# A change to a kernel

A Trainium2 kernel in raw Bass. Each change is traced through the code before it is run; then its result is given, and at the end why.

## The inputs

From the reference program:

~~~python
kernel_name = 'mk_xattn_ffn_d4_seqx_r8_530e8c'
~~~

The reference program's inputs, by name, type and shape:

~~~text
x: float32 [4, 256, 256]
itok_BxS_13_99985: int32 [4, 256]
ctx_2048: float32 [4, 256, 256]
L0_ffn_w1: float32 [682, 256]
L0_ffn_w3: float32 [682, 256]
L0_ffn_w2: float32 [256, 682]
L1_xattn_w: float32 [256]
L1_xattn_u: float32 [256]
L1_ffn_gate_weight: float32 [64, 256]
L1_ffn_inv_mapping: int32 [8, 8]
L1_ffn_mask_up_W: float32 [8, 256, 8]
L1_ffn_gate_W: float32 [8, 176, 256]
L1_ffn_gate_qa: float32 [8, 8, 8, 256]
L1_ffn_gate_qb: float32 [8, 8, 176, 8]
L1_ffn_gate_scale: float32 [8, 176]
L1_ffn_up_W: float32 [8, 176, 256]
L1_ffn_up_qa: float32 [8, 8, 8, 256]
L1_ffn_up_qb: float32 [8, 8, 176, 8]
L1_ffn_up_scale: float32 [8, 176]
L1_ffn_down_W: float32 [8, 256, 176]
L1_ffn_down_qa: float32 [8, 8, 8, 176]
L1_ffn_down_qb: float32 [8, 8, 256, 8]
L1_ffn_down_scale: float32 [8, 256]
L1_ffn_sh_gate_W: float32 [352, 256]
L1_ffn_sh_up_W: float32 [352, 256]
L1_ffn_sh_down_W: float32 [256, 352]
L2_xattn_Wq: float32 [256, 256]
L2_xattn_bq: float32 [256]
L2_xattn_Wkv: float32 [256, 512]
L2_xattn_bkv: float32 [512]
L2_xattn_Wp: float32 [256, 256]
L2_xattn_bp: float32 [256]
L2_ffn_w1: float32 [704, 256]
L2_ffn_w2: float32 [704, 256]
L2_ffn_w3: float32 [256, 704]
L3_xattn_Wq: float32 [256, 256]
L3_xattn_Wg: float32 [256, 256]
L3_xattn_bg: float32 [256]
L3_xattn_Wkv: float32 [512, 256]
L3_xattn_Wo: float32 [256, 256]
L3_ffn_gate_w: float32 [1024, 256]
L3_ffn_up_w: float32 [1024, 256]
L3_ffn_down_w: float32 [256, 1024]
~~~

## The kernel

This version passes the check below. Parts that the changes do not touch are left out, as marked.

~~~python
from contextlib import ExitStack
import math
import concourse.bass as bass
from concourse import mybir
ALU = mybir.AluOpType
ACT = mybir.ActivationFunctionType
AX = mybir.AxisListType
F32 = mybir.dt.float32
BF16 = mybir.dt.bfloat16
I32 = mybir.dt.int32
P = 128
D = 256
KC = D // P
BATCH = 4
SEQ = 256
TOK = BATCH * SEQ
TT = TOK // P
HALF = 512
TH = TOK // HALF
TOKENS_PER_EXPERT = 12500 // 4
NF = 8
NK = 8
NR = 8
# ... lines 24 to 33 stand in the diff
MX_BLOCK = 32
MX_MAX = 448.0
LN_EPS = 1e-5
def chunks(n):
    return [(a, min(P, n - a)) for a in range(0, n, P)]
def build(nc, a, out, stop=None):
    H0 = a["L0_ffn_w1"].shape[0]
    H1 = a["L1_ffn_sh_gate_W"].shape[0]
    H2 = a["L2_ffn_w1"].shape[0]
    H3 = a["L3_ffn_gate_w"].shape[0]
    with ExitStack() as ctx:
        def sb(name, shape, dt=F32):
            return ctx.enter_context(nc.sbuf_tensor(name, shape, dt))
        def sem(name):
            return ctx.enter_context(nc.semaphore(name))
        ps = ctx.enter_context(nc.psum_tensor("ps", [P, 8, 512], F32))
        x_t = sb("x_t", [P, KC, TOK])
        xn_t = sb("xn_t", [P, KC, TOK])
# ... lines 52 to 57 left out
        ident = sb("ident", [P, P])
# ... lines 59 to 100 left out
        mu_t = c([D])
        rep = c([P])
        sc_rep = c([P])
        group_mask = c([NF])
# ... lines 105 to 109 left out
        gates_f = [c([TOK]) for _ in range(2)]
        moe_at = c.at / 256
# ... lines 112 to 121 stand in the diff
                  no=c([BATCH, SEQ]), e3=c([BATCH, SEQ]), e4=c([BATCH, SEQ]), num=c([BATCH, SEQ]),
                  den=c([BATCH, SEQ]))
        c = Cut(0)
# ... lines 125 to 132 stand in the diff
        k_s = c([HEADS, TOK], BF16)
        v_tok = c([TT, D], BF16)
# ... lines 135 to 142 left out
        att_small = dict(amax=c([TT * HEADS]), inv=c([TT * HEADS]), sq=c([TT, HEADS]), sk=c([TT * HEADS]),
# ... lines 144 to 154 left out
        att_pt = c2([4, TT, P], BF16)
# ... lines 156 to 189 left out
        dve_step, act_step, pool_step = sem("dve_step"), sem("act_step"), sem("pool_step")
        const_ready = sem("const_ready")
        load = {n: sem("load_" + n) for n in ("ctx", "x", "tid", "l0", "l1", "mu", "wku", "inv", "moe0", "moe1",
                                               "l2x", "l2", "l3x", "l3")}
        turned, evac_act, evac_dve = sem("turned"), sem("evac_act"), sem("evac_dve")
        weights_fixed = sem("weights_fixed")
        x_ready = sem("x_ready")
        ln_mean, ln_xc, ln_sq, ln_var, ln_sd, xn_ready = (sem(n) for n in (
            "ln_mean", "ln_xc", "ln_sq", "ln_var", "ln_sd", "xn_ready"))
        hid_ready, act_ready, gated, hid_used, y_ready = (sem(n) for n in (
            "hid_ready", "act_ready", "gated", "hid_used", "y_ready"))
        tern_part, tern_sum = sem("tern_part"), sem("tern_sum")
# ... lines 202 to 217 stand in the diff
        lx_kv, lx_min_r, lx_exp_r, lx_kf, lx_v, lx_sum, lx_bd = (sem(n) for n in (
            "lx_kv", "lx_min_r", "lx_exp_r", "lx_kf", "lx_v", "lx_sum", "lx_bd"))
        lx_qg, lx_qmin_r, lx_act, lx_qf, lx_att, lx_or = (sem(n) for n in (
            "lx_qg", "lx_qmin_r", "lx_act", "lx_qf", "lx_att", "lx_or"))
        xt_turned, xt_copied, xq_ready, xq_turned, xq_copied = (sem(n) for n in (
            "xt_turned", "xt_copied", "xq_ready", "xq_turned", "xq_copied"))
        m_gu, m_act, m_h, m_ht, m_htc, m_o, m_res = (sem(n) for n in (
            "m_gu", "m_act", "m_h", "m_ht", "m_htc", "m_o", "m_res"))
        stored = [sem("stored_even"), sem("stored_odd")]
        groups = []
        def turn_in(rows, nat, dst, wait, fixed):
# ... lines 229 to 235 left out
            for r0, ws in todo:
# ... lines 237 to 239 left out
                groups.append((turns, [(dst[:, :, r0:r0 + n], P, 0, 256, n)], wait, fixed))
# ... lines 241 to 288 left out
        def pe_turn(pe, name):
            for g in range(*marks[name]):
# ... lines 291 to 299 left out
                last.then_inc(turned, 1)
        def copy_out(eng, name, parity):
            for g in range(*marks[name]):
                if g % 2 != parity:
                    continue
                eng.wait_ge(turned, g + 1)
                for dst, m, col, step, n in groups[g][1]:
                    k = dst.shape[1]
                    src = ps[0:m, 6 + g % 2, col:col + k * step].rearrange("p (k n) -> p k n", k=k)[:, :, 0:n]
# ... lines 309 to 319 left out
        l0x = dict(name="l0x", n=4 * KC, rows=[P] * 4 * KC,
# ... lines 321 to 325 left out
        unit = 0
        halves = 0
        for s in (l0x, l0, l1, l2):
# ... lines 329 to 340 stand in the diff
        block = ctx.enter_context(nc.Block())
        @block.sync
        def _(sp):
            sp.dma_start(x_nat, a["x"].rearrange("b (c p) d -> p (b c) d", p=P)).then_inc(load["x"], 16)
            sp.dma_start(ctx_nat, a["ctx_2048"].rearrange("b (c p) d -> p (b c) d", p=P)).then_inc(load["ctx"], 16)
            sp.dma_start(tid, a["itok_BxS_13_99985"].rearrange("b s -> (b s)").partition_broadcast(P)
                         ).then_inc(load["tid"], 16)
            def rows_in(dst, src, s):
                full = src.shape[0] // P
                sp.dma_start(dst[:, 0:full, :], src[0:full * P, :].rearrange("(c p) d -> p c d", p=P)).then_inc(s, 16)
                if src.shape[0] % P:
                    sp.dma_start(dst[0:src.shape[0] % P, full, :], src[full * P:, :]).then_inc(s, 16)
            for w, n in zip(w_l0, ("L0_ffn_w1", "L0_ffn_w3", "L0_ffn_w2")):
                rows_in(w, a[n], load["l0"])
            for w, n in zip(w_l1, ("L1_ffn_sh_gate_W", "L1_ffn_sh_up_W", "L1_ffn_sh_down_W")):
                rows_in(w, a[n], load["l1"])
            sp.dma_start(gw_nat[0:NE, :], a["L1_ffn_gate_weight"]).then_inc(load["mu"], 16)
            for k in range(KC):
                sp.dma_start(mu_nat[:, k], a["L1_ffn_mask_up_W"][:, k * P:(k + 1) * P, :].rearrange("f p k -> p f k")
                             ).then_inc(load["mu"], 16)
            sp.dma_start(inv_row[0:NE], a["L1_ffn_inv_mapping"].rearrange("f k -> (f k)").partition_broadcast(NE)
                         ).then_inc(load["inv"], 16)
            def load_slot(f, s):
                b = slots[s]
                done = load[f"moe{s}"]
# ... lines 366 to 387 stand in the diff
            for n, d in (("L1_xattn_w", wk["w"]), ("L1_xattn_u", wk["u"])):
                sp.dma_start(d, a[n].rearrange("(k p) -> p k", p=P),
# ... lines 390 to 396 stand in the diff
                sp.dma_start(d, s.rearrange("(k p) n -> p k n", p=P)).then_inc(load["l2x"], 16)
            bkv = a["L2_xattn_bkv"]
            sp.dma_start(bq_row, a["L2_xattn_bq"].unsqueeze(0)).then_inc(load["l2x"], 16)
            sp.dma_start(bk_row, bkv[0:D].unsqueeze(0)).then_inc(load["l2x"], 16)
            sp.dma_start(att_small["bvp"], bkv[D:2 * D].rearrange("(k p) -> p k", p=P),
                             allow_slow_non_contiguous=True).then_inc(load["l2x"], 16)
            sp.dma_start(att_small["bpp"], a["L2_xattn_bp"].rearrange("(k p) -> p k", p=P),
                             allow_slow_non_contiguous=True).then_inc(load["l2x"], 16)
            sp.wait_ge(x_ready, 2 * LN["l2"] + 2)
            for w, n in zip(w_l2, ("L2_ffn_w1", "L2_ffn_w2", "L2_ffn_w3")):
                rows_in(w, a[n], load["l2"])
            for w, n in zip(lx_nat, ("L3_xattn_Wq", "L3_xattn_Wg", "L3_xattn_Wo", "L3_xattn_Wkv")):
                rows_in(w, a[n], load["l3x"])
            sp.dma_start(bg, a["L3_xattn_bg"].rearrange("(k p) -> p k", p=P),
                             allow_slow_non_contiguous=True).then_inc(load["l3x"], 16)
            sp.wait_ge(x_ready, 2 * LN["l3"] + 2)
# ... lines 413 to 415 left out
            for t in range(TT):
                sp.wait_ge(m_res, t + 1)
                sp.dma_start(rows[t], res[:, t % 2, :]).then_inc(stored[t % 2], 16)
            for s in stored:
                sp.wait_ge(s, 16 * TT // 2)
        @block.gpsimd
        def _(pool):
            made = 0
            def step(ins):
                nonlocal made
# ... lines 426 to 431 stand in the diff
            step(pool.affine_select(out=ident[:, :], in_=ones[:, :], compare_op=ALU.is_equal, fill=0.0, base=0,
                                    pattern=[[-1, P]], channel_multiplier=1))
            step(pool.tensor_copy(ident_b[:, :], ident[:, :]))
# ... lines 435 to 460 left out
            pool.sem_inc(const_ready, 1)
        @block.tensor
        def _(pe):
            def mm(o, l, r, start, stop):
                return pe.matmul(o, l, r, start=start, stop=stop)
# ... lines 466 to 483 left out
            def ffn(s):
                L = LN[s["name"]]
                for h in range(TH):
                    pe.wait_ge(xn_ready, 2 * L + h + 1)
                    def down(i):
# ... lines 489 to 511 left out
            def ternary(n):
                pe.wait_ge(tern_part, n)
                st = tern_s if n == 1 else tern_s2
                mm(ps[:, 4, 0:6], ones[:, :], st[:, 0:6], True, True).then_inc(tern_sum, 1)
# ... lines 516 to 539 left out
            for t in range(TT):
                last = pe.transpose(ps[0:NE, 1 + t // 4, (t % 4) * P:(t % 4 + 1) * P], rt["wd"][:, t, :], ident[:, :])
            last.then_inc(rt_wdt, 1)
            pe.wait_ge(rt_wdt_sb, 1)
            for t in range(TT):
                last = mm(ps[:, 3, t * NE:(t + 1) * NE], rt["wdT"][0:NE, t * P:(t + 1) * P], esel[0:NE, :], True, True)
            last.then_inc(rt_flat, 1)
            pe.wait_ge(rt_gt, 1)
            for t in range(TT):
# ... lines 549 to 639 stand in the diff
            pe.wait_ge(xn_ready, 2 * LN["l2x"] + 2)
            pe.wait_ge(load["l2x"], 16 * 7)
            for t in range(TT):
                for j, (src, w, row) in enumerate(((xn_t, wq2, bq_row), (ctx_t, wkv2, bk_row))):
# ... lines 644 to 647 left out
                    for k in range(KC):
                        mm(o, src[:, k, t * P:(t + 1) * P], w[:, k, 0:D], k == 0, False)
                    mm(o, ones[0:1, :], row, False, True).then_inc(pj_ready, 1)
# ... lines 651 to 658 left out
            for n in range(2 * HEADS):
                src = (q3, k3)[n // HEADS]
# ... lines 661 to 677 left out
            def scores(t, i):
                t, i = t + i // HEADS, i % HEADS
                for kh in range(2):
                    last = mm(ps[:, 2 * (i % 2) + kh, :], q_s[0:3 * HD, i, bass.ds(t * P, P)],
                              k_s[0:3 * HD, i, kh * 512:(kh + 1) * 512], True, True)
                last.then_inc(att_s, 1)
# ... lines 684 to 696 stand in the diff
                    last = mm(ps[:, 6, j * HD:(j + 1) * HD], att_pt[:, j % 4, k, :],
                              v_tok[:, k, j * HD:(j + 1) * HD], k == 0, k == TT - 1)
                if j == HEADS - 1:
                    last.then_inc(att_o, 1)
            def query_tile(t, final):
                for i in range(4, HEADS + 4):
                    if i < HEADS or not final:
                        pe.wait_ge(att_exp, t * HEADS + (i - 1))
                        scores(t, i)
                    values(t, i - 4)
                    if i - 2 < HEADS or not final:
# ... lines 708 to 710 left out
            pe.wait_ge(att_exp, 1)
            scores(0, 2)
            turn_probs(0, 0)
            pe.wait_ge(att_exp, 2)
# ... lines 715 to 719 left out
            pe.wait_ge(att_o_used, TT + 1)
# ... lines 721 to 831 left out
        def _(act):
# ... lines 833 to 842 left out
            def ffn(s, func, scale=None):
                for h in range(TH):
                    for i in range(s["n"]):
# ... lines 846 to 850 left out
                        act.activation(act_buf[0:r, u % 2, :], ps[0:r, 2 * (u % 2), :], func,
                                       scale=1.0 if scale is None else scale[0:r, :]).then_inc(act_ready, 1)
# ... lines 853 to 873 left out
            act.activation(rt["wdT"][0:NE, :].rearrange("p (a b) -> p a b", a=2), ps[0:NE, 1:3, :], ACT.Copy
                           ).then_inc(rt_wdt_sb, 1)
            act.wait_ge(exp_in, 10)
            act.activation(rt["fm"], rt["fm"], ACT.Exp).then_inc(exp_out, 1)
# ... lines 878 to 909 stand in the diff
                if n % 2 == 0:
                    act.wait_ge(head_turned, n + 1)
# ... lines 912 to 914 left out
                    act.activation(dst[0:3 * HD, n % HEADS, :], ps[0:3 * HD, n % 2, :].bitcast(BF16), ACT.Copy
                                   ).then_inc(head_copied, 1)
            def exponentials(t, i):
                act.wait_ge(att_bias, t * HEADS + (i + 1))
                if not (isinstance(t, int) and t * HEADS + i < 2):
                    act.wait_ge(att_round, t * HEADS + (i - 1))
                t, i = t + i // HEADS, i % HEADS
                act.activation(att_e[:, i % 2, :].rearrange("p (a b) -> p a b", a=2),
                               ps[:, 2 * (i % 2):2 * (i % 2) + 2, :], ACT.Exp,
                               bias=att_small["bias"][:, i % 2:i % 2 + 1],
# ... lines 925 to 934 stand in the diff
                        exponentials(t, i)
                    probs_copy(t, i - 2)
# ... lines 937 to 942 left out
            with act.Fori(0, TT - 1) as t:
# ... lines 944 to 969 left out
            for t in range(TT):
# ... lines 971 to 973 left out
                act.activation(h_act.rearrange("p (a b) -> p a b", a=2), ps[:, 0:2, :], ACT.Silu).then_inc(m_act, 1)
# ... lines 975 to 977 left out
                act.activation(hq_t.rearrange("p a b -> p (a b)").rearrange("p (a b) -> p a b", a=2), ps[:, 4:6, :],
                               ACT.Copy).then_inc(m_htc, 1)
        @block.vector
        def _(dve):
            made = 0
            def step(ins):
                nonlocal made
                made += 1
                ins.then_inc(dve_step, 1)
                dve.wait_ge(dve_step, made)
            TS, TTN, STT = dve.tensor_scalar, dve.tensor_tensor, dve.scalar_tensor_tensor
# ... lines 989 to 1001 left out
            def add_y(h, scalar=None):
                y = ps[:, 4:6, :]
                if scalar is None:
                    return TTN(x_t[:, :, tok(h)], y, x_t[:, :, tok(h)], ALU.add)
                return STT(x_t[:, :, tok(h)], y, scalar, x_t[:, :, tok(h)], ALU.mult, ALU.add)
            def ffn(s, gate, y_scale=None):
                for h in range(TH):
# ... lines 1009 to 1017 left out
                    add_y(h, y_scale).then_inc(x_ready, 1)
# ... lines 1019 to 1072 left out
            for k in range(KC):
# ... lines 1074 to 1090 left out
                dve.sem_inc(exp_in, 2)
# ... lines 1092 to 1094 left out
                dve.sem_inc(exp_in, 2)
# ... lines 1096 to 1110 left out
                TTN(xx, xx, W["num"], ALU.add).then_inc(x_ready, 1)
# ... lines 1112 to 1114 left out
            dve.wait_ge(load["inv"], 16)
# ... lines 1116 to 1129 left out
            dve.sem_inc(exp_in, 1)
# ... lines 1131 to 1140 left out
            STT(R["wd"], R["mr"][:, :, 0:NE], -2.0, R["sc"][:, :, 0:NE], ALU.is_equal, ALU.mult).then_inc(rt_wd, 1)
# ... lines 1142 to 1144 left out
            step(dve.tensor_reduce(R["gt"][:, :, NE:GATES], R["fl"].rearrange("p t (f k) -> p t f k", k=NK), AX.X, ALU.add))
            step(TS(R["fm"], R["fl"], 0.0, -1e9, ALU.is_equal, ALU.mult))
            step(TTN(R["fm"], R["fm"], R["fl"], ALU.add))
            step(dve.tensor_reduce(R["gmx"], fm, AX.X, ALU.max))
            step(TTN(fm, fm, b3(R["gmx"], NK), ALU.subtract))
            dve.sem_inc(exp_in, 1)
            dve.wait_ge(exp_out, 10)
            step(dve.tensor_reduce(R["gmx"], fm, AX.X, ALU.add))
            step(dve.reciprocal(R["gmx"], R["gmx"]))
            TTN(R["gt"][:, :, 0:NE].rearrange("p t (f k) -> p t f k", k=NK),
                R["fm"].rearrange("p t (f k) -> p t f k", k=NK),
# ... lines 1156 to 1202 stand in the diff
            ffn(l1, gate_std)
            layer_norm("l2x")
            A = att_small
            for t in range(TT):
                for j in range(2):
# ... lines 1208 to 1211 left out
                    else:
                        TS(q_tok[:, t, :], ps[:, n % 4, 0:D], 1.0 / math.sqrt(HD), None, ALU.mult
# ... lines 1214 to 1223 left out
            TS(vn_t, v_t, ROUND, None, ALU.subtract).then_inc(vn_ready, 1)
# ... lines 1225 to 1259 left out
            def row_bias(t, i):
                n, b = t * HEADS + (i + 1), i % 2
                dve.wait_ge(att_s, n)
                dve.tensor_reduce(A["nm"][:, b:b + 1], ps[:, 2 * b:2 * b + 2, :], AX.XY, ALU.max, negate=True
                                  ).then_inc(att_max, 1)
                dve.wait_ge(att_max, n)
                TS(A["bias"][:, b:b + 1], A["nm"][:, b:b + 1], A["sq"][:, bass.ds(t + i // HEADS, 1), i % HEADS],
                   math.log(255.0), ALU.mult, ALU.add).then_inc(att_bias, 1)
            def rounding(t, j):
                dve.wait_ge(att_exp, t * HEADS + (j + 1))
                if not (isinstance(t, int) and t * HEADS + j < 2):
                    dve.wait_ge(att_t, t * HEADS + (j - 1))
                TS(att_p[:, j % 2, :], att_e[:, j % 2, :], ROUND, ROUND, ALU.add, ALU.subtract).then_inc(att_round, 1)
            def query_tile(t, final):
                for i in range(4, HEADS + 4):
                    if i < HEADS or not final:
# ... lines 1276 to 1286 stand in the diff
                TTN(o_tok[:, bass.ds(t, 1), :].rearrange("p a (h d) -> p (a h) d", d=HD),
                    ps[:, 6, 0:D].rearrange("p (h d) -> p h d", d=HD), b3(A["rz"], HD), ALU.mult
                    ).then_inc(att_o_used, 1)
            dve.sem_inc(att_o_used, 1)
# ... lines 1291 to 1300 left out
            for n in range(4):
                h, k = divmod(n, 2)
                dve.wait_ge(ot_turned, n + 1)
                TS(o_t[:, k, tok(h)], ps[:, n, :], A["sv"][:, k:k + 1], None, ALU.mult).then_inc(ot_copied, 1)
# ... lines 1305 to 1319 left out
            for t in range(TT):
# ... lines 1321 to 1323 left out
                TS(lx_min[:, t % 2, :], ps[:, t % 2, 0:D], 0.0, None, ALU.min).then_inc(lx_min_r, 1)
                dve.wait_ge(lx_exp_r, t + 1)
                STT(kf[:, t, :], ps[:, t % 2, 0:D], 0.0, lx_exp[:, t % 2, :], ALU.max, ALU.add).then_inc(lx_kf, 1)
# ... lines 1327 to 1332 left out
            dve.sem_inc(lx_bd, 1)
            for h in range(TH):
                dve.wait_ge(lx_qg, 2 * h + 1)
                TS(lx_qmin, ps[:, 0:2, :], 0.0, None, ALU.min).then_inc(lx_qmin_r, 1)
                dve.wait_ge(lx_act, 3 * h + 1)
                STT(lx_q, ps[:, 0:2, :], 0.0, lx_qmin, ALU.max, ALU.add).then_inc(lx_qf, 1)
# ... lines 1339 to 1345 left out
                TTN(x_t[:, :, tok(h)], ps[:, 0:2, :], x_t[:, :, tok(h)], ALU.add).then_inc(x_ready, 1)
# ... lines 1347 to 1416 left out
~~~

## The check

Each version is built for the chip and then run in the instruction-level simulator with its race detector on. The run must end, and the outputs must be finite and agree with the reference within bounds. A version can fail by a data race, a semaphore race, a deadlock, NaN or inf, wrong values, a read of memory that it has not written, or a refusal by the build. The simulator fills memory that was never written with NaN and refuses most reads of bytes that still belong to an earlier tile.

## Change 1, to the kernel above

~~~diff
--- before.py
+++ after.py
@@ -24,10 +24,10 @@
 NE = NF * NK
 TOP = 6
 INNER = 176
-IC = 88
-NI = INNER // IC
+REST = INNER - P
+PACK = 64 + REST
 GATES = NE + NF
-SLOT_LOADED = 16 * 15
+SLOT_LOADED = 16 * 21
 HEADS = 16
 HD = D // HEADS
 ROUND = 1.5 * 2.0 ** 23
@@ -112,10 +112,11 @@
         slots = []
         for _ in range(2):
             slots.append(dict(
-                g=c([NI, D]), u=c([NI, D]), d=c([KC, INNER]), qa=c([D]), dqa=c([INNER]),
-                qb=c([NI, P]), dqb=c([KC, NK * NR]), gs=c([NI]), us=c([NI]), ds=c([KC]),
-                gT=c([KC, INNER]), uT=c([KC, INNER]), dT=c([NI, D]), qaT=c([KC, P]), dqbT=c([D]),
-                dqaT=c([NI, NK * NR]), qbT=c([INNER])))
+                main=c([2, D]), rest=c([D]), qa=c([D]),
+                d=c([KC, PACK + P]), dqa=c([PACK + P]), qb=c([P]), qb_rest=c([P]),
+                s_main=c([2]), s_rest=c([1]), s_down=c([KC]),
+                mainT=c([2, KC, P]), restT=c([KC, PACK]), qaT=c([KC, P]), qbT=c([P]), qb_restT=c([PACK]),
+                dqaT=c([64]), dqa_restT=c([64]), dT=c([D]), packT=c([D])))
         c = Cut(0)
         wk = dict(w=c([KC]), u=c([KC]), wb=c([SEQ]), o=c([BATCH, SEQ + 1]), p=c([BATCH, SEQ + 1]),
                   q=c([BATCH, SEQ + 1]), e1=c([BATCH, SEQ]), e2=c([BATCH, SEQ]), ev=c([BATCH, SEQ]),
@@ -125,8 +126,8 @@
         rt = dict(mx=c([TT]), sum=c([TT]), e=c([TT, NE]), sc=c([TT, NE + 2]), top=c([TT, 8]),
                   mr=c([TT, NE + 2]), wd=c([TT, NE]), wdT=c([TOK]), fl=c([TT, NE]), fm=c([TT, NE]),
                   gmx=c([TT * NF]), gt=c([TT, GATES]))
-        moe = dict(xe=c([TH, KC, HALF]), wr=c([HALF]), sr=c([HALF]), aw=c([HALF]), awd=c([HALF]),
-                   s=c([2, HALF]), h=c([NI, HALF]))
+        moe = dict(xe=c([TH, KC, HALF]), wr=c([TH, HALF]), sr=c([TH, HALF]), aw=c([HALF]),
+                   s=c([2, HALF]), h=c([HALF]), pack=c([HALF]))
         assert c.at / 256 < 75
         c = Cut(0)
         q_s = c([HEADS, TOK], BF16)
@@ -202,16 +203,17 @@
         exp_in, exp_out = sem("exp_in"), sem("exp_out")
         rt_logits, rt_wd, rt_wdt, rt_wdt_sb, rt_flat, rt_gt, rt_gatest, rt_gates_sb = (sem(n) for n in (
             "rt_logits", "rt_wd", "rt_wdt", "rt_wdt_sb", "rt_flat", "rt_gt", "rt_gatest", "rt_gates_sb"))
-        moe_masked, moe_fixed, moe_turned, moe_ev_act, moe_ev_dve = (sem(n) for n in (
-            "moe_masked", "moe_fixed", "moe_turned", "moe_ev_act", "moe_ev_dve"))
-        moe_mu, moe_xe, moe_wr, moe_a, moe_aw, moe_h, moe_s, moe_sm, moe_hg, moe_ad, moe_awd, moe_y, moe_x = (
-            sem(n) for n in ("moe_mu", "moe_xe", "moe_wr", "moe_a", "moe_aw", "moe_h", "moe_s", "moe_sm",
-                             "moe_hg", "moe_ad", "moe_awd", "moe_y", "moe_x"))
+        moe_masked, moe_fixed, moe_turn_a, moe_turn_d, moe_ev_act, moe_ev_dve, slots_clear = (sem(n) for n in (
+            "moe_masked", "moe_fixed", "moe_turn_a", "moe_turn_d", "moe_ev_act", "moe_ev_dve", "slots_clear"))
+        (moe_mu, moe_wrm, moe_srm, moe_xe, moe_wr, moe_sr, moe_a, moe_aw, moe_h, moe_s, moe_sm, moe_hg, moe_ad,
+         moe_awd, moe_y, moe_x) = (sem(n) for n in (
+             "moe_mu", "moe_wrm", "moe_srm", "moe_xe", "moe_wr", "moe_sr", "moe_a", "moe_aw", "moe_h", "moe_s",
+             "moe_sm", "moe_hg", "moe_ad", "moe_awd", "moe_y", "moe_x"))
         pj_ready, pj_used, v_ready, qk_split, head_turned, head_copied = (sem(n) for n in (
             "pj_ready", "pj_used", "v_ready", "qk_split", "head_turned", "head_copied"))
         vn_ready, vn_turned, v_copied = sem("vn_ready"), sem("vn_turned"), sem("v_copied")
-        att_s, att_max, att_bias, att_exp, att_round, att_t, att_eva, att_evd, att_o, att_o_used = (sem(n) for n in (
-            "att_s", "att_max", "att_bias", "att_exp", "att_round", "att_t", "att_eva", "att_evd", "att_o",
+        att_s, att_max, att_bias, att_exp, att_round, att_t, att_copied, att_o, att_o_used = (sem(n) for n in (
+            "att_s", "att_max", "att_bias", "att_exp", "att_round", "att_t", "att_copied", "att_o",
             "att_o_used"))
         att_rz = sem("att_rz")
         ot_turned, ot_copied, att_done = sem("ot_turned"), sem("ot_copied"), sem("att_done")
@@ -329,12 +331,6 @@
             s["u0"], s["y0"] = unit, halves
             unit += TH * s["n"]
             halves += TH
-        def by_vector(j):
-            return j % 4 == 3
-        def turned_copied(t, j):
-            if by_vector(j):
-                return att_evd, t * (HEADS // 4) + (j + 1) // 4
-            return att_eva, t * (HEADS * 3 // 4) + (j + 1 - (j + 1) // 4)
         LN = dict(l0x=0, l0=1, wkv=2, l1=3, l2x=4, l2=5, l3x=6, l3=7)
         def tok(h):
             return slice(h * HALF, (h + 1) * HALF)
@@ -366,22 +362,30 @@
                 f1 = bass.ds(f, 1)
                 def go(dst, src, columns=False):
                     sp.dma_start(dst, src, allow_slow_non_contiguous=columns).then_inc(done, 16)
-                go(b["g"][0:IC], a["L1_ffn_gate_W"][f1].rearrange("f (c p) d -> p (f c) d", p=IC))
-                go(b["u"][0:IC], a["L1_ffn_up_W"][f1].rearrange("f (c p) d -> p (f c) d", p=IC))
-                go(b["d"], a["L1_ffn_down_W"][f1].rearrange("f (c p) d -> p (f c) d", p=P))
-                go(b["qa"][0:64], a["L1_ffn_gate_qa"][f1].rearrange("f k r d -> (f k r) d"))
-                go(b["qa"][64:128], a["L1_ffn_up_qa"][f1].rearrange("f k r d -> (f k r) d"))
-                go(b["dqa"][0:64], a["L1_ffn_down_qa"][f1].rearrange("f k r d -> (f k r) d"))
-                for i in range(NI):
-                    for j, n in enumerate(("L1_ffn_gate_qb", "L1_ffn_up_qb")):
-                        go(b["qb"][0:IC, i, 64 * j:64 * j + 64].rearrange("p (k r) -> p k r", k=NK),
-                           a[n][f1, :, i * IC:(i + 1) * IC, :].rearrange("f k p r -> p (f k) r"))
+                for j, (w, qb, qa, sc) in enumerate((
+                        ("L1_ffn_gate_W", "L1_ffn_gate_qb", "L1_ffn_gate_qa", "L1_ffn_gate_scale"),
+                        ("L1_ffn_up_W", "L1_ffn_up_qb", "L1_ffn_up_qa", "L1_ffn_up_scale"))):
+                    r0 = 64 * j
+                    go(b["main"][:, j, :], a[w][f1, 0:P].rearrange("f p d -> p (f d)"))
+                    go(b["rest"][r0:r0 + REST], a[w][f1, P:INNER].rearrange("f p d -> p (f d)"))
+                    go(b["qa"][r0:r0 + 64], a[qa][f1].rearrange("f k r d -> (f k r) d"))
+                    go(b["qb"][:, r0:r0 + 64].rearrange("p (k r) -> p k r", k=NK),
+                       a[qb][f1, :, 0:P, :].rearrange("f k p r -> p (f k) r"))
+                    go(b["qb_rest"][r0:r0 + REST, r0:r0 + 64].rearrange("p (k r) -> p k r", k=NK),
+                       a[qb][f1, :, P:INNER, :].rearrange("f k p r -> p (f k) r"))
+                    go(b["s_main"][:, j:j + 1], a[sc][f1, 0:P].rearrange("f p -> p f"), True)
+                    go(b["s_rest"][r0:r0 + REST], a[sc][f1, P:INNER].rearrange("f p -> p f"), True)
+                down = a["L1_ffn_down_W"][f1].rearrange("f (c p) d -> p (f c) d", p=P)
+                go(b["d"][:, :, PACK:], down[:, :, 0:P])
+                go(b["d"][:, :, 64:PACK], down[:, :, P:INNER])
+                dqa = a["L1_ffn_down_qa"][f1].rearrange("f k r d -> (f k r) d")
+                go(b["dqa"][0:64, PACK:], dqa[:, 0:P])
+                go(b["dqa"][0:64, 64:PACK], dqa[:, P:INNER])
                 for i in range(KC):
-                    go(b["dqb"][:, i, :].rearrange("p (k r) -> p k r", k=NK),
+                    go(b["d"][:, i, 0:64].rearrange("p (k r) -> p k r", k=NK),
                        a["L1_ffn_down_qb"][f1, :, i * P:(i + 1) * P, :].rearrange("f k p r -> p (f k) r"))
-                go(b["gs"][0:IC], a["L1_ffn_gate_scale"][f1].rearrange("f (c p) -> p (f c)", p=IC), True)
-                go(b["us"][0:IC], a["L1_ffn_up_scale"][f1].rearrange("f (c p) -> p (f c)", p=IC), True)
-                go(b["ds"], a["L1_ffn_down_scale"][f1].rearrange("f (c p) -> p (f c)", p=P), True)
+                go(b["s_down"], a["L1_ffn_down_scale"][f1].rearrange("f (c p) -> p (f c)", p=P), True)
+            sp.wait_ge(slots_clear, 1)
             load_slot(0, 0)
             load_slot(1, 1)
             sp.wait_ge(x_ready, 2 * LN["wkv"] + 2)
@@ -390,7 +394,8 @@
                              allow_slow_non_contiguous=True).then_inc(load["wku"], 16)
             with sp.Fori(1, NF // 2) as pair:
                 for s in range(2):
-                    sp.wait_ge(moe_turned, pair * 10 + (5 * s - 5))
+                    sp.wait_ge(moe_turn_a, pair * 4 + (2 * s - 2))
+                    sp.wait_ge(moe_turn_d, pair * 4 + (2 * s - 2))
                     load_slot(pair * 2 + s, s)
             sp.wait_ge(x_ready, 2 * LN["l2x"] + 2)
             for d, s in ((wq2, a["L2_xattn_Wq"]), (wkv2, a["L2_xattn_Wkv"]), (wp2, a["L2_xattn_Wp"])):
@@ -426,6 +431,12 @@
                 made += 1
                 ins.then_inc(pool_step, 1)
                 pool.wait_ge(pool_step, made)
+            for b in slots:
+                step(pool.memset(b["rest"], 0.0))
+                step(pool.memset(b["qb_rest"], 0.0))
+                step(pool.memset(b["dqa"], 0.0))
+                step(pool.memset(b["s_rest"], 0.0))
+            pool.sem_inc(slots_clear, 1)
             step(pool.memset(ones[:, :], 1.0))
             step(pool.memset(mean_w[:, :], 1.0 / D))
             step(pool.memset(eps_col[:, :], LN_EPS))
@@ -549,91 +560,114 @@
                 last = pe.transpose(ps[0:GATES, 1 + t // 4, (t % 4) * P:(t % 4 + 1) * P], rt["gt"][:, t, :], ident[:, :])
             last.then_inc(rt_gatest, 1)
             pe.wait_ge(rt_gates_sb, 1)
-            def turn_slot(pair, s):
-                b, f = slots[s], pair * 2 + s
-                pe.wait_ge(load[f"moe{s}"], pair * SLOT_LOADED + SLOT_LOADED)
+            def turned(m, bank, col, src):
+                n = src.shape[0]
+                return pe.transpose(ps[0:m, bank, col:col + n], src, ident[0:n, 0:n])
+            def turn_first(f, s):
+                b = slots[s]
                 pe.wait_ge(moe_fixed, f + 1)
-                def bank(g):
-                    return 6 + (g + s) % 2
-                def turn(m, g, col, src):
-                    n = src.shape[0]
-                    w = src.shape[0]
-                    return pe.transpose(ps[0:m, bank(g), col:col + w], src, ident[0:n, 0:n])
-                pe.wait_ge(moe_ev_dve, f * 2 + 1)
                 for k in range(KC):
-                    for i in range(NI):
-                        last = turn(P, 0, k * 256 + i * IC, b["g"][0:IC, i, k * P:(k + 1) * P])
-                last.then_inc(moe_turned, 1)
-                pe.wait_ge(moe_ev_act, f * 3 + 1)
+                    turned(P, 1, k * P, b["qa"][:, k * P:(k + 1) * P])
+                turned(PACK, 1, 320, b["dqa"][0:64, 0:PACK])
+                turned(P, 1, 256, b["dqa"][0:64, PACK:]).then_inc(moe_turn_a, 1)
+                for j in range(2):
+                    for k in range(KC):
+                        last = turned(P, 3, (2 * j + k) * P, b["main"][:, j, k * P:(k + 1) * P])
+                last.then_inc(moe_turn_d, 1)
+            def turn_second(f, s):
+                b = slots[s]
                 for k in range(KC):
-                    for i in range(NI):
-                        last = turn(P, 1, k * 256 + i * IC, b["u"][0:IC, i, k * P:(k + 1) * P])
-                last.then_inc(moe_turned, 1)
-                pe.wait_ge(moe_ev_act, f * 3 + 2)
-                for i in range(NI):
-                    for r in range(KC):
-                        last = turn(IC, 2, i * 256 + r * P, b["d"][:, r, i * IC:(i + 1) * IC])
-                last.then_inc(moe_turned, 1)
-                pe.wait_ge(moe_ev_dve, f * 2 + 2)
+                    turned(P, 1, k * PACK, b["rest"][0:PACK, k * P:(k + 1) * P])
+                turned(P, 1, 256, b["qb"])
+                turned(P, 1, 384, b["qb_rest"][0:PACK]).then_inc(moe_turn_a, 1)
                 for k in range(KC):
-                    turn(P, 3, k * P, b["qa"][:, k * P:(k + 1) * P])
-                for r in range(KC):
-                    last = turn(64, 3, 256 + r * P, b["dqb"][:, r, :])
-                last.then_inc(moe_turned, 1)
-                pe.wait_ge(moe_ev_act, f * 3 + 3)
-                for i in range(NI):
-                    turn(P, 4, 256 + i * IC, b["qb"][0:IC, i, :])
-                for i in range(NI):
-                    last = turn(IC, 4, i * 64, b["dqa"][0:64, i * IC:(i + 1) * IC])
-                last.then_inc(moe_turned, 1)
-                pe.wait_ge(moe_ev_act, f * 3 + 4)
-                pe.wait_ge(moe_ev_dve, f * 2 + 3)
-            def expert(f, s):
-                b = slots[s]
-                pe.wait_ge(moe_masked, f + 1)
+                    turned(P, 3, k * P, b["d"][:, k, PACK:])
+                for k in range(KC):
+                    last = turned(PACK, 3, 256 + k * P, b["d"][:, k, 0:PACK])
+                last.then_inc(moe_turn_d, 1)
+            def correction(f, s, h):
+                n = f * 2 + h
+                g = gates_f[s][0:GATES, tok(h)]
+                if h == 0:
+                    pe.wait_ge(moe_masked, f + 1)
+                    pe.wait_ge(moe_ev_act, f * 2 + 1)
+                if not (isinstance(f, int) and n == 0):
+                    pe.wait_ge(moe_sr, n)
+                mm(ps[:, 7, :], rep[0:GATES, :], g, True, True).then_inc(moe_wrm, 1)
+                for o in range(KC):
+                    last = mm(ps[:, o, :], mu_t[0:GATES, o * P:(o + 1) * P], g, True, True)
+                last.then_inc(moe_mu, 1)
+                pe.wait_ge(moe_wr, n + 1)
+                mm(ps[:, 7, :], sc_rep[0:GATES, :], g, True, True).then_inc(moe_srm, 1)
+            def codes(f, s, h):
+                n = f * 2 + h
+                if h == 0:
+                    pe.wait_ge(moe_ev_act, f * 2 + 1)
+                pe.wait_ge(moe_xe, n + 1)
+                for k in range(KC):
+                    last = mm(ps[:, 0, :], slots[s]["qaT"][:, k, :], moe["xe"][:, h, k, :], k == 0, k == KC - 1)
+                last.then_inc(moe_a, 1)
+            def inner(f, s, h, last_expert):
+                n = f * 2 + h
+                b, xe, aw = slots[s], moe["xe"][:, h], moe["aw"]
+                if h == 0:
+                    pe.wait_ge(moe_ev_act, f * 2 + 2)
+                if h == 0:
+                    pe.wait_ge(moe_ev_dve, f * 2 + 2)
+                elif not last_expert:
+                    pe.wait_ge(moe_ev_dve, f * 2 + 3)
+                for k in range(KC):
+                    mm(ps[:, 2, :], b["mainT"][:, 0, k, :], xe[:, k, :], k == 0, False)
+                for k in range(KC):
+                    mm(ps[0:PACK, 4, :], b["restT"][:, k, :], xe[:, k, :], k == 0, False)
+                for k in range(KC):
+                    mm(ps[:, 3, :], b["mainT"][:, 1, k, :], xe[:, k, :], k == 0, False)
+                pe.wait_ge(moe_aw, n + 1)
+                mm(ps[:, 2, :], b["qbT"][0:64, :], aw[0:64, :], False, True).then_inc(moe_h, 1)
+                mm(ps[:, 3, :], b["qbT"][64:128, :], aw[64:128, :], False, True).then_inc(moe_h, 1)
+                mm(ps[0:PACK, 4, :], b["qb_restT"], aw, False, True).then_inc(moe_h, 1)
+            def down_codes(f, s, h):
+                n = f * 2 + h
+                pe.wait_ge(moe_hg, n * 2 + 2)
+                mm(ps[0:64, 2, :], slots[s]["dqaT"], moe["h"], True, False)
+                mm(ps[0:64, 2, :], slots[s]["dqa_restT"][64:PACK, :], moe["pack"][64:PACK, :], False, True
+                   ).then_inc(moe_ad, 1)
+            def result(f, s, h):
+                n = f * 2 + h
+                pe.wait_ge(moe_x, n + 1)
+                for o in range(KC):
+                    mm(ps[:, 5 + o, :], slots[s]["dT"][:, o * P:(o + 1) * P], moe["h"], True, False)
+                pe.wait_ge(moe_awd, n + 1)
+                for o in range(KC):
+                    last = mm(ps[:, 5 + o, :], slots[s]["packT"][0:PACK, o * P:(o + 1) * P], moe["pack"][0:PACK, :],
+                              False, True)
+                last.then_inc(moe_y, 1)
+            def unit(f, s, h, final):
+                ahead = (f, s, 1) if h == 0 else (f + 1, 1 - s, 0)
+                inner(f, s, h, final)
+                if not final or h == 0:
+                    correction(*ahead)
+                down_codes(f, s, h)
+                if not final or h == 0:
+                    codes(*ahead)
+                if not final:
+                    (turn_first, turn_second)[h](f + 1, 1 - s)
+                result(f, s, h)
+            turn_first(0, 0)
+            pe.wait_ge(moe_ev_act, 1)
+            pe.wait_ge(moe_ev_dve, 1)
+            turn_second(0, 0)
+            pe.wait_ge(moe_ev_act, 2)
+            pe.wait_ge(moe_ev_dve, 2)
+            correction(0, 0, 0)
+            codes(0, 0, 0)
+            with pe.Fori(0, NF // 2 - 1) as pair:
+                for s in range(2):
+                    for h in range(TH):
+                        unit(pair * 2 + s, s, h, False)
+            for f in (NF - 2, NF - 1):
                 for h in range(TH):
-                    n = f * 2 + h
-                    g = gates_f[s][0:GATES, tok(h)]
-                    for o in range(KC):
-                        mm(ps[:, o, :], mu_t[0:GATES, o * P:(o + 1) * P], g, True, True)
-                    mm(ps[:, 2, :], rep[0:GATES, :], g, True, True)
-                    mm(ps[:, 3, :], sc_rep[0:GATES, :], g, True, True).then_inc(moe_mu, 1)
-                    pe.wait_ge(moe_xe, n + 1)
-                    xe = moe["xe"][:, h]
-                    for k in range(KC):
-                        last = mm(ps[:, 0, :], b["qaT"][:, k, :], xe[:, k, :], k == 0, k == KC - 1)
-                    last.then_inc(moe_a, 1)
-                    for i in range(NI):
-                        ba, bb = ((1, 2), (3, 0))[i]
-                        pe.wait_ge(moe_wr, n * 2 + (1 + i))
-                        if i:
-                            pe.wait_ge(moe_aw, n + 1)
-                        cs = slice(i * IC, (i + 1) * IC)
-                        for k in range(KC):
-                            mm(ps[0:IC, ba, :], b["gT"][:, k, cs], xe[:, k, :], k == 0, False)
-                        for k in range(KC):
-                            mm(ps[0:IC, bb, :], b["uT"][:, k, cs], xe[:, k, :], k == 0, False)
-                        if i == 0:
-                            pe.wait_ge(moe_aw, n + 1)
-                        mm(ps[0:IC, ba, :], b["qbT"][0:64, cs], moe["aw"][0:64, :], False, True)
-                        mm(ps[0:IC, bb, :], b["qbT"][64:128, cs], moe["aw"][64:128, :], False, True
-                           ).then_inc(moe_h, 1)
-                    for i in range(NI):
-                        pe.wait_ge(moe_hg, n * 2 + (1 + i))
-                        last = mm(ps[0:64, 1, :], b["dqaT"][0:IC, i, :], moe["h"][0:IC, i, :], i == 0, i == NI - 1)
-                    last.then_inc(moe_ad, 1)
-                    pe.wait_ge(moe_x, n + 1)
-                    for o in range(KC):
-                        for i in range(NI):
-                            mm(ps[:, 4 + o, :], b["dT"][0:IC, i, o * P:(o + 1) * P], moe["h"][0:IC, i, :], i == 0, False)
-                    pe.wait_ge(moe_awd, n + 1)
-                    for o in range(KC):
-                        last = mm(ps[:, 4 + o, :], b["dqbT"][0:64, o * P:(o + 1) * P], moe["awd"][0:64, :], False, True)
-                    last.then_inc(moe_y, 1)
-            with pe.Fori(0, NF // 2) as pair:
-                for s in range(2):
-                    turn_slot(pair, s)
-                    expert(pair * 2 + s, s)
+                    unit(f, f % 2, h, f == NF - 1)
             pe.wait_ge(moe_x, 2 * NF + 1)
             ffn(l1)
             layer_norm("l2x")
@@ -684,13 +718,13 @@
             def turn_probs(t, j):
                 pe.wait_ge(att_round, t * HEADS + (j + 1))
                 if not (isinstance(t, int) and t * HEADS + j < 2):
-                    pe.wait_ge(*turned_copied(t, j - 2))
+                    pe.wait_ge(att_copied, t * HEADS + (j - 1))
                 o = ps[:, 4 + j % 2, :].bitcast(BF16)
                 for k in range(TT):
                     last = pe.transpose(o[:, k * P:(k + 1) * P], att_p[:, j % 2, k * P:(k + 1) * P], ident_b[:, :])
                 last.then_inc(att_t, 1)
             def values(t, j):
-                pe.wait_ge(*turned_copied(t, j))
+                pe.wait_ge(att_copied, t * HEADS + (j + 1))
                 if j == 0:
                     pe.wait_ge(att_o_used, t + 1)
                 for k in range(TT):
@@ -878,32 +912,44 @@
             act.wait_ge(rt_gatest, 1)
             act.activation(gates_t[0:GATES, :].rearrange("p (a b) -> p a b", a=2), ps[0:GATES, 1:3, :], ACT.Copy
                            ).then_inc(rt_gates_sb, 1)
-            def turn_slot(pair, s):
-                b, f = slots[s], pair * 2 + s
-                act.wait_ge(moe_turned, f * 5 + 1)
-                act.activation(b["gT"], ps[:, 6 + s % 2, :].rearrange("p (k n) -> p k n", k=KC)[:, :, 0:INNER],
-                               ACT.Copy).then_inc(moe_ev_act, 1)
-                act.wait_ge(moe_turned, f * 5 + 3)
-                act.activation(b["dT"][0:IC], ps[0:IC, 6 + s % 2, :].rearrange("p (k n) -> p k n", k=NI),
-                               ACT.Copy).then_inc(moe_ev_act, 1)
-                act.wait_ge(moe_turned, f * 5 + 5)
-                act.activation(b["dqaT"][0:IC], ps[0:IC, 6 + s % 2, 0:NI * 64].rearrange("p (k n) -> p k n", k=NI),
-                               ACT.Copy)
-                act.activation(b["qbT"], ps[:, 6 + s % 2, 256:256 + INNER], ACT.Copy).then_inc(moe_ev_act, 1)
-            def expert(f, s):
+            def copy_first(f, s):
+                b = slots[s]
+                act.wait_ge(moe_turn_a, f * 2 + 1)
+                act.activation(b["qaT"], ps[:, 1, 0:256].rearrange("p (k n) -> p k n", k=KC), ACT.Copy)
+                act.activation(b["dqa_restT"][0:PACK], ps[0:PACK, 1, 320:384], ACT.Copy)
+                act.activation(b["dqaT"], ps[:, 1, 256:320], ACT.Copy).then_inc(moe_ev_act, 1)
+            def copy_second(f, s):
+                b = slots[s]
+                act.wait_ge(moe_turn_a, f * 2 + 2)
+                act.activation(b["restT"], ps[:, 1, 0:KC * PACK].rearrange("p (k n) -> p k n", k=KC), ACT.Copy)
+                act.activation(b["qbT"], ps[:, 1, 256:384], ACT.Copy)
+                act.activation(b["qb_restT"], ps[:, 1, 384:384 + PACK], ACT.Copy).then_inc(moe_ev_act, 1)
+            def spread(f, s, h):
+                n = f * 2 + h
+                act.wait_ge(moe_wrm, n + 1)
+                act.activation(moe["wr"][:, h, :], ps[:, 7, :], ACT.Copy).then_inc(moe_wr, 1)
+                act.wait_ge(moe_srm, n + 1)
+                act.activation(moe["sr"][:, h, :], ps[:, 7, :], ACT.Copy).then_inc(moe_sr, 1)
+            def unit(f, s, h, final):
+                n = f * 2 + h
+                act.wait_ge(moe_h, n * 3 + 1)
+                act.activation(moe["s"][:, 0, :], ps[:, 2, :], ACT.Silu).then_inc(moe_s, 1)
+                act.wait_ge(moe_h, n * 3 + 3)
+                act.activation(moe["s"][64:PACK, 1, :], ps[0:REST, 4, :], ACT.Silu).then_inc(moe_s, 1)
+                if not final or h == 0:
+                    spread(*((f, s, 1) if h == 0 else (f + 1, 1 - s, 0)))
+                if not final:
+                    (copy_first, copy_second)[h](f + 1, 1 - s)
+            copy_first(0, 0)
+            copy_second(0, 0)
+            spread(0, 0, 0)
+            with act.Fori(0, NF // 2 - 1) as pair:
+                for s in range(2):
+                    for h in range(TH):
+                        unit(pair * 2 + s, s, h, False)
+            for f in (NF - 2, NF - 1):
                 for h in range(TH):
-                    n = f * 2 + h
-                    act.wait_ge(moe_mu, n + 1)
-                    act.activation(moe["wr"], ps[:, 2, :], ACT.Copy).then_inc(moe_wr, 1)
-                    act.activation(moe["sr"], ps[:, 3, :], ACT.Copy).then_inc(moe_wr, 1)
-                    for i in range(NI):
-                        act.wait_ge(moe_h, n * 2 + (1 + i))
-                        act.activation(moe["s"][0:IC, i, :], ps[0:IC, (1, 3)[i], :], ACT.Silu).then_inc(moe_s, 1)
-            act.sem_inc(moe_ev_act, 1)
-            with act.Fori(0, NF // 2) as pair:
-                for s in range(2):
-                    turn_slot(pair, s)
-                    expert(pair * 2 + s, s)
+                    unit(f, f % 2, h, f == NF - 1)
             ffn(l1, ACT.Silu)
             layer_norm("l2x")
             for n in range(2 * HEADS):
@@ -925,10 +971,9 @@
                                scale=att_small["sq"][:, bass.ds(t, 1), i],
                                accum_out=att_small["z"][:, bass.ds(t, 1), i]).then_inc(att_exp, 1)
             def probs_copy(t, j):
-                if not by_vector(j % HEADS):
-                    act.wait_ge(att_t, t * HEADS + (j + 1))
-                    act.activation(att_pt[:, j % 4].rearrange("p a b -> p (a b)"),
-                                   ps[:, 4 + j % 2, :].bitcast(BF16), ACT.Copy).then_inc(att_eva, 1)
+                act.wait_ge(att_t, t * HEADS + (j + 1))
+                act.activation(att_pt[:, j % 4].rearrange("p a b -> p (a b)"),
+                               ps[:, 4 + j % 2, :].bitcast(BF16), ACT.Copy).then_inc(att_copied, 1)
             def query_tile(t, final):
                 for i in range(4, HEADS + 2 if final else HEADS + 4):
                     if i < HEADS or not final:
@@ -1156,47 +1201,75 @@
                 R["gmx"].rearrange("p (t f) -> p t f", f=NF).unsqueeze(3).to_broadcast([P, TT, NF, NK]),
                 ALU.mult).then_inc(rt_gt, 1)
             dve.wait_ge(rt_gates_sb, 1)
-            def turn_slot(pair, s):
-                b, f = slots[s], pair * 2 + s
-                dve.wait_ge(load[f"moe{s}"], pair * SLOT_LOADED + SLOT_LOADED)
+            def scale_and_mask(f, s, round_):
+                b = slots[s]
+                dve.wait_ge(load[f"moe{s}"], round_ * SLOT_LOADED + SLOT_LOADED)
+                for j in range(2):
+                    v = b["qb"][:, 64 * j:64 * j + 64]
+                    TS(v, v, b["s_main"][:, j:j + 1], None, ALU.mult)
+                v = b["qb_rest"][0:PACK]
+                TS(v, v, b["s_rest"][0:PACK], None, ALU.mult)
+                v = b["d"][:, :, 0:64]
+                TTN(v, v, b["s_down"].unsqueeze(2).to_broadcast([P, KC, 64]), ALU.mult).then_inc(moe_fixed, 1)
                 TS(gates_f[s][0:GATES, :], gates_t[0:GATES, :], group_mask[0:GATES, bass.ds(f, 1)], None, ALU.mult
                    ).then_inc(moe_masked, 1)
-                for j, n in enumerate(("gs", "us")):
-                    v = b["qb"][0:IC, :, 64 * j:64 * j + 64]
-                    TTN(v, v, b[n][0:IC, :].unsqueeze(2).to_broadcast([IC, NI, 64]), ALU.mult)
-                TTN(b["dqb"], b["dqb"], b["ds"].unsqueeze(2).to_broadcast([P, KC, 64]), ALU.mult).then_inc(moe_fixed, 1)
-                dve.wait_ge(moe_turned, f * 5 + 2)
-                dve.tensor_copy(b["uT"], ps[:, 6 + (1 + s) % 2, :].rearrange("p (k n) -> p k n", k=KC)[:, :, 0:INNER]
+            def copy_first(f, s):
+                dve.wait_ge(moe_turn_d, f * 2 + 1)
+                dve.tensor_copy(slots[s]["mainT"].rearrange("p a k n -> p (a k n)"), ps[:, 3, :]
                                 ).then_inc(moe_ev_dve, 1)
-                dve.wait_ge(moe_turned, f * 5 + 4)
-                bk = 6 + (1 + s) % 2
-                dve.tensor_copy(b["qaT"], ps[:, bk, 0:256].rearrange("p (k n) -> p k n", k=KC))
-                dve.tensor_copy(b["dqbT"][0:64, :], ps[0:64, bk, 256:512]).then_inc(moe_ev_dve, 1)
-            def expert(f, s):
+            def copy_second(f, s):
+                dve.wait_ge(moe_turn_d, f * 2 + 2)
+                dve.tensor_copy(slots[s]["dT"], ps[:, 3, 0:256])
+                dve.tensor_copy(slots[s]["packT"][0:PACK], ps[0:PACK, 3, 256:512]).then_inc(moe_ev_dve, 1)
+            def corrected(f, s, h):
+                dve.wait_ge(moe_mu, f * 2 + (h + 1))
+                TTN(moe["xe"][:, h], ps[:, 0:2, :], xn_t[:, :, tok(h)], ALU.add).then_inc(moe_xe, 1)
+            def weighted_codes(f, s, h):
+                n = f * 2 + h
+                dve.wait_ge(moe_a, n + 1)
+                dve.wait_ge(moe_wr, n + 1)
+                TTN(moe["aw"], ps[:, 0, :], moe["wr"][:, h, :], ALU.mult).then_inc(moe_aw, 1)
+            def unit(f, s, h, final, round_):
+                n = f * 2 + h
                 M = moe
+                dve.wait_ge(moe_s, n * 2 + 1)
+                dve.wait_ge(moe_sr, n + 1)
+                TTN(M["s"][:, 0, :], M["s"][:, 0, :], M["sr"][:, h, :], ALU.mult).then_inc(moe_sm, 1)
+                dve.wait_ge(moe_sm, n * 2 + 1)
+                dve.wait_ge(moe_h, n * 3 + 2)
+                TTN(M["h"], ps[:, 3, :], M["s"][:, 0, :], ALU.mult).then_inc(moe_hg, 1)
+                v = M["s"][64:PACK, 1, :]
+                dve.wait_ge(moe_s, n * 2 + 2)
+                TTN(v, v, M["sr"][64:PACK, h, :], ALU.mult).then_inc(moe_sm, 1)
+                dve.wait_ge(moe_sm, n * 2 + 2)
+                TTN(M["pack"][64:PACK, :], ps[64:PACK, 4, :], v, ALU.mult).then_inc(moe_hg, 1)
+                ahead = (f, s, 1) if h == 0 else (f + 1, 1 - s, 0)
+                if not final or h == 0:
+                    corrected(*ahead)
+                dve.wait_ge(moe_ad, n + 1)
+                TTN(M["pack"][0:64, :], ps[0:64, 2, :], M["wr"][0:64, h, :], ALU.mult).then_inc(moe_awd, 1)
+                if not final or h == 0:
+                    weighted_codes(*ahead)
+                if not final:
+                    (copy_first, copy_second)[h](f + 1, 1 - s)
+                dve.wait_ge(moe_y, n + 1)
+                TTN(x_t[:, :, tok(h)], ps[:, 5:7, :], x_t[:, :, tok(h)], ALU.add).then_inc(moe_x, 1)
+                if h == 1 and round_ is not None:
+                    scale_and_mask(f + 2, s, round_)
+            dve.sem_inc(moe_x, 1)
+            scale_and_mask(0, 0, 0)
+            copy_first(0, 0)
+            copy_second(0, 0)
+            scale_and_mask(1, 1, 0)
+            corrected(0, 0, 0)
+            weighted_codes(0, 0, 0)
+            with dve.Fori(0, NF // 2 - 1) as pair:
+                for s in range(2):
+                    for h in range(TH):
+                        unit(pair * 2 + s, s, h, False, pair + 1)
+            for f in (NF - 2, NF - 1):
                 for h in range(TH):
-                    n = f * 2 + h
-                    dve.wait_ge(moe_mu, n + 1)
-                    TTN(M["xe"][:, h], ps[:, 0:2, :], xn_t[:, :, tok(h)], ALU.add).then_inc(moe_xe, 1)
-                    dve.wait_ge(moe_a, n + 1)
-                    dve.wait_ge(moe_wr, n * 2 + 2)
-                    TTN(M["aw"], ps[:, 0, :], M["wr"], ALU.mult).then_inc(moe_aw, 1)
-                    for i in range(NI):
-                        dve.wait_ge(moe_s, n * 2 + (1 + i))
-                        TTN(M["s"][0:IC, i, :], M["s"][0:IC, i, :], M["sr"][0:IC, :], ALU.mult).then_inc(moe_sm, 1)
-                        dve.wait_ge(moe_sm, n * 2 + (1 + i))
-                        TTN(M["h"][0:IC, i, :], ps[0:IC, (2, 0)[i], :], M["s"][0:IC, i, :], ALU.mult
-                            ).then_inc(moe_hg, 1)
-                    dve.wait_ge(moe_ad, n + 1)
-                    TTN(M["awd"][0:64, :], ps[0:64, 1, :], M["wr"][0:64, :], ALU.mult).then_inc(moe_awd, 1)
-                    dve.wait_ge(moe_y, n + 1)
-                    add_y(h).then_inc(moe_x, 1)
-            dve.sem_inc(moe_ev_dve, 1)
-            dve.sem_inc(moe_x, 1)
-            with dve.Fori(0, NF // 2) as pair:
-                for s in range(2):
-                    turn_slot(pair, s)
-                    expert(pair * 2 + s, s)
+                    unit(f, f % 2, h, f == NF - 1, None)
             def gate_std(h, i, r, s, ga, up, hid):
                 return TTN(hid, up, s, ALU.mult)
             dve.wait_ge(moe_x, 2 * NF + 1)
@@ -1276,11 +1349,6 @@
                         row_bias(t, i)
                     if i - 1 < HEADS or not final:
                         rounding(t, i - 1)
-                    j = i - 3
-                    if by_vector(j) and j < HEADS:
-                        dve.wait_ge(att_t, t * HEADS + (j + 1))
-                        dve.tensor_copy(att_pt[:, j % 4].rearrange("p a b -> p (a b)"),
-                                        ps[:, 4 + j % 2, :].bitcast(BF16)).then_inc(att_evd, 1)
                 dve.wait_ge(att_o, t + 1)
                 dve.reciprocal(A["rz"], A["z"][:, bass.ds(t, 1), :].rearrange("p a h -> p (a h)")).then_inc(att_rz, 1)
                 dve.wait_ge(att_rz, t + 1)
~~~

### Trace

1. Hunks, in order.
   - Constants: `REST`=48, `PACK`=112, `SLOT_LOADED`=16*21.
   - Slot dict: new `main/rest/d/dqa/qb/qb_rest` and transposed buffers.
   - `moe`: `wr`, `sr` per half; `h`, `pack`; `awd` gone.
   - Semaphores: `moe_turn_a/d`, `slots_clear`, `moe_wrm`, `moe_srm`, `moe_sr`, `att_copied`.
   - `turned_copied` and `by_vector` removed.
   - SP: new slot DMAs and reload waits. Pool: memsets of four buffers per slot.
   - PE, ACT, DVE: expert loop software-pipelined over n = 2f+h, banks 0–7.
   - Attention: all probability copies moved to ACT.

2. Space. Old slot: 4230 words. New: 512+256+256+480+240+128+128+5+512+224+256+128+112+64+64+256+256 = 3877. `moe` grows from 6144 to 6656 words; with `rt` at 4848 that is 11504, about 45 in units of 256 against the asserted 75, before any rounding in `Cut`. It fits.

3. Load count. Per j there are main, rest, qa, qb, qb_rest, s_main, s_rest: 7, so 14. Two down, two dqa, two dqb, one s_down: 21. That matches `SLOT_LOADED`. Round 3 waits for 4*336 = 1344, and pair 1..3 plus the two first loads give four rounds per slot. The view `"f p d -> p (f d)"` groups a size-1 f with d; the printed lines do not show how the builder treats that stride, so a small doubt remains.

4. Are bytes read that nobody wrote? `rest[0:PACK]` has rows 0:48 and 64:112 loaded; 48:64 come from the memset. `qb_rest` off-diagonal blocks, `dqa[:,0:64]` and `s_rest` rows 48:64 come from memsets too. `d` is covered 0:64, 64:112, 112:240. Pool waits each memset in `step`, then `slots_clear`; SP waits on it before loading. In-place scaling keeps the zeros at zero, and reloads leave those bytes alone. Closed by `sp.wait_ge(slots_clear, 1)`.

5. Do early memsets hit another live buffer? The base of the slot region is in left-out lines. The old code already issued `load_slot(0, 0)` and `load_slot(1, 1)` without any wait after the first loads, and the new total is smaller, but the internal layout moved, so this cannot be closed entirely from the printed lines.

6. Slot reload. Pair 1, s=0 waits for both turn semaphores at 2, the two turns of f=0; last, pair 3, s=1 waits for 12, the turns of f=5. DVE's scaling reads precede `moe_fixed`, on which PE waited. Raw buffers are free by then.

7. Algebra of the packing. Gate rest lands at ps[0:48,4], up rest at ps[64:112,4]. ACT moves gate rows into `s[64:112,1]`; in and out starts 0 and 64 are separate operands. DVE multiplies ps[64:112,4] by s[64:112] into `pack[64:112]`. `qb_restT` contracts all 128 rows of `aw`, its zero blocks separating gate from up. `dqa_restT[64:112]` pairs with `pack[64:112]`. `packT` rows 0:64 hold scaled dqb and 64:112 the down rest, matching `pack`. The result equals the old sum. DVE's two SBUF inputs in `TTN(v, v, M["sr"][64:PACK, h, :])` both start at 64, the same quadrant.

8. PE banks, first trip. `turn_first(0,0)` uses banks 1 and 3: `rt_gates_sb` frees bank 1 from ACT, `moe_fixed` places DVE past its earlier reads. `turn_second` follows `moe_ev_act`≥1 and `moe_ev_dve`≥1. Then both ≥2 before `correction(0,0,0)`; those values come after all earlier ACT and DVE work, so banks 0, 7 and the rest are free.

9. Middle trip, f=2, h=0, n=4.
   - `inner` waits ev_act≥6 and ev_dve≥6, so banks 1 and 3 are copied out. Bank 2's last reader is awd of n=3, waited on in `result`. Bank 4's is the second hg of n=3, waited on in `down_codes`.
   - `correction(2,0,1)` writes banks 0 and 1 after `moe_aw`≥5, whose producer read bank 0. Bank 7 waits `moe_sr`≥5, then `moe_wr`≥6 between its two uses.
   - `down_codes` rewrites bank 2 after hg≥10, which follows the SiLU read via `moe_s`.
   - `codes` waits xe≥6, so the DVE read of banks 0:2 is over before `turn_first(3,1)` rewrites bank 1. Bank 3 was released by the same hg≥10.
   - `result` writes 5 and 6 after `moe_x`≥5, four additions plus the initial 1.
   For h=1, `inner` waits ev_dve≥7, copy_first of f=3; `correction(3,1,0)` waits ev_act≥7. `turn_second(3,1)` comes after both, and after hg≥12 and xe≥7, which cover the last DVE reads of banks 3 and 1.

10. Could one bank be touched by two engines at once? ACT reads bank 2 only after its group closes at `moe_h` 3n+1, while PE goes on in 3 and 4. DVE reads bank 4 after ACT through `moe_s` 2n+2. DVE's awd read of bank 2 overlaps only PE work in 0, 1, 3; `result` uses 5 and 6. The Trainium skill demands guards per bank and quadrant, and these are met.

11. SBUF reuse. `s[0]` for n+1 is written after `moe_h` of n+1, behind hg of n. `wr[:,h]` is rewritten after a PE `wrm` that follows `moe_awd` of two units earlier. `h` and `pack` are rewritten after `moe_y`. `gates_f[s]` for f+2 is written after `moe_y` of (f,1), later than its last correction. Transposed buffers are rewritten after a later PE turn; the skill states matmuls complete in program order. ACT's three copies carry one increment on the last; the skill gives ACT a strict FIFO, and PE waits on that last one.

12. Deadlock? Within a unit PE needs aw(n), then wr(n+1), hg(n), xe(n+1), x(n-1), awd(n). DVE gives hg(n), xe(n+1), awd(n), aw(n+1), copy, then x(n). ACT gives both SiLUs, then spread and copy. PE signals `moe_mu` before waiting on wr, and each wait points to earlier work. No cycle.

13. Last trips. The loop covers f=0..5 and scales up to f+2=7 in round 3. f=6 still turns f=7. At f=7 h=0 only correction and codes for h=1 run; h=1 runs nothing ahead, and `elif not last_expert` skips ev_dve 17, which never arrives. `moe_x` ends at 17 = 2*NF+1.

14. Names. The PE-local `turned` shadows the semaphore only inside that block; `pe_turn` is defined in `build` and keeps the outer one.

15. Attention. `probs_copy` runs for i-2 = 2..17, or 2..15 in the final tile; the first two are in left-out lines. `att_copied` for j reaches 16t+j+1, as `values` waits, and `turn_probs` waits j-1 for copy j-2. Slot j%4 is free since `values(j-2)` precedes `turn_probs(j)` on PE. ACT's exponential i needs scores i, which need only older work: exponential i-2 through `att_exp`, and what PE's earlier turns and values waited for, older copies included. No cycle.

16. Weighing. No certain fault was found. The residual doubts are the size-1 grouping in step 3 (a build refusal) and the hidden slot base in step 5. The riskiest new access is the bank 1 reuse between turns and corrections, closed by `pe.wait_ge(moe_ev_act, f * 2 + 1)` and `pe.wait_ge(moe_xe, n + 1)`. The forecast is a pass.

Verdict before the run: it passes the check (chance of passing: 82 in 100).

### Result

The version passed the check.

## Why change 1 passed

A near version failed with a data race:

~~~text
PsumBankConflict: PSUM bank conflict (core 0): PE WRITE(ps) and the earlier Activation READ(ps) both use PSUM bank 7, partitions 0-31, and nothing orders them: the earlier instruction is Activation instruction #78 and engine PE is only synchronized with Activation instructions through #77.
Prior Instruction I-3406 : ACT Activation wait:S[moe_srm]>=1 out=[dt.float32@arena_set+7920:[[38400, 128], [1, 512]]] in=[dt.float32@ps_set+3584:[[4096, 128], [1, 512]], 0, 1, 0] func=ActivationFunctionType.Copy  update:S[moe_sr]++1
[cut]
~~~

From that version to this one:

~~~diff
--- before.py
+++ after.py
@@ -591,4 +591,7 @@
                 if h == 0:
                     pe.wait_ge(moe_masked, f + 1)
+                    pe.wait_ge(moe_ev_act, f * 2 + 1)
+                if not (isinstance(f, int) and n == 0):
+                    pe.wait_ge(moe_sr, n)
                 mm(ps[:, 7, :], rep[0:GATES, :], g, True, True).then_inc(moe_wrm, 1)
                 for o in range(KC):
~~~

The weakest place is the pipelined `correction`. PE issues it for unit n+1 before the `moe_hg` wait of unit n, while bank 7 serves twice: weights, then scales.

In the near version PE had the scale product of n=0 in bank 7, and ACT read it with `act.wait_ge(moe_srm, n + 1)`. Before the next `mm(ps[:, 7, :], rep[0:GATES, :], g, True, True)`, PE waited on `moe_xe`, on `moe_ev_act` and `moe_ev_dve` at 2, and on `moe_aw`; none of these follows the `moe_sr` copy. PE's own earlier `pe.wait_ge(moe_wr, n + 1)` covers only the first copy, and the DVE producer of `moe_aw` also waits for `moe_wr` but not `moe_sr`. So PE knew of ACT #77, evidently the `moe_wr` copy, and not #78. The message names that copy by `moe_srm` and `moe_sr`; its output offset 7920 is `sr` for h=0 (4848+2048+1024).

`pe.wait_ge(moe_sr, n)` closes it: for n=1 it asks for 1, the update of #78. The other added wait, `moe_ev_act` at `f * 2 + 1`, keeps bank 1 from being overwritten before `copy_first` has read it. The printed message does not exercise that one, and its absence alone is not run.

The rule is in the message and in the Trainium skill's PSUM page: engines sharing a bank and quadrant must be ordered. The page says a collision raises an error and mostly corrupts reads.

On a chip. No chip run of this version is shown, and a pass in the simulator leaves that open.

The trace in hindsight. Step 9 decided it: its "Bank 7 waits `moe_sr`≥5, then `moe_wr`≥6 between its two uses" contains the wait the near version lacked there (`moe_sr`), and its `moe_ev_act`≥7 is the other. Step 16 ranks bank 1 as riskiest and names the other added wait; the near run broke at bank 7.

The pass settles in the simulator the doubts of steps 3 and 5, the size-1 grouping and the hidden slot base. Step 5 rests on left-out lines, and step 15 partly does, for the first two probability copies and the body around `turn_probs`.

To carry over. When a loop is software-pipelined so that PE writes a PSUM bank earlier, check that PE's waits cover the last reader of that bank, not just an earlier copy by the same engine.
